# A change to a kernel

A Trainium2 kernel in Tile for eight cores. Each change is traced through the code before it is run; then its result is given, and at the end why.

## The inputs

From the reference program:

~~~python
kernel_name = 'mk_cond_seq_d1_seqx_r2_b22e02'
~~~

The reference program's inputs, by name, type and shape, before any split over the cores:

~~~text
x: bfloat16 [2, 2048, 576]
cond_1152: bfloat16 [2, 576]
L0_cond_W_qkv: bfloat16 [576, 1728]
L0_cond_b_qkv: bfloat16 [1728]
L0_cond_W_proj: bfloat16 [576, 576]
L0_cond_b_proj: bfloat16 [576]
L0_cond_W_fc1: bfloat16 [576, 2304]
L0_cond_b_fc1: bfloat16 [2304]
L0_cond_W_fc2: bfloat16 [2304, 576]
L0_cond_b_fc2: bfloat16 [576]
L0_cond_W_ada: bfloat16 [576, 3456]
L0_cond_b_ada: bfloat16 [3456]
~~~

## The kernel

This version passes the check below.

~~~python
import concourse.bass as bass
import concourse.tile as tile
from concourse import mybir
from concourse.masks import make_identity
from contextlib import ExitStack
BF = mybir.dt.bfloat16
F32 = mybir.dt.float32
ACT = mybir.ActivationFunctionType
ALU = mybir.AluOpType
B, L, C, H, D, FF = 2, 2048, 576, 16, 36, 2304
GROUPS = [list(range(8))]
KT = [(k * 128, min(128, C - k * 128)) for k in range(5)]
NS = 0.513
R = 64
EPS = 1e-6
def input_shard_spec():
    return {
        "x": (("core_a",), None, None),
        "cond_1152": (("core_a",), None),
    }
def kernel(tc, ins, outs):
    with ExitStack() as es:
        es.enter_context(tc.manual_schedule(engines={mybir.EngineType.PE, mybir.EngineType.Pool}))
        _body(tc, es, ins, outs)
class Misc:
    SWITCH = 218.0
    def __init__(self):
        self.tasks = []
        self.done = set()
        self.now = 0.0
        self.open = None
    def add(self, gen, tag=None, chain=None, cost=0.0, front=False):
        t = {"g": gen, "tag": tag, "chain": chain, "ready": 0.0, "cost": cost}
        if front:
            self.tasks.insert(front - 1, t)
        else:
            self.tasks.append(t)
    def left(self):
        return sum(max(0.0, t["cost"]) for t in self.tasks)
    def _pick(self, force):
        if self.open is not None:
            return self.open
        seen = set()
        best = None
        for t in self.tasks:
            if t["chain"] not in seen or t["chain"] is None:
                if t["ready"] <= self.now:
                    return t
                if best is None or t["ready"] < best["ready"]:
                    best = t
            seen.add(t["chain"])
        if force and best is not None:
            self.now = max(self.now, best["ready"])
            return best
        return None
    def step(self, force=False):
        t = self._pick(force)
        if t is None:
            return None
        try:
            v = next(t["g"])
        except StopIteration:
            self.tasks.remove(t)
            if t["tag"]:
                self.done.add(t["tag"])
            self.open = None
            return 0.0
        if isinstance(v, tuple):
            t["ready"] = self.now + v[1]
            self.open = None
            return 0.0
        self.open = t
        t["cost"] -= v
        self.now += v
        return v
    def run(self, budget):
        spent = 0.0
        while spent < budget:
            v = self.step()
            if v is None:
                break
            spent += v
        if spent:
            self.now += self.SWITCH
        return spent
    def need(self, tag):
        while tag not in self.done:
            assert self.step(force=True) is not None
    def seg(self, tag, n=1):
        t = next((t for t in self.tasks if t["tag"] == tag), None)
        while t is not None and n:
            v = next(t["g"], None)
            if v is None:
                self.tasks.remove(t)
                self.done.add(tag)
                return
            if isinstance(v, tuple):
                n -= 1
    def drain(self):
        while self.tasks:
            self.step(force=True)
def _body(tc, es, ins, outs):
    nc = tc.nc
    ec = es.enter_context
    x, cond, out = ins["x"], ins["cond_1152"], outs[0]
    w_qkv, b_qkv = ins["L0_cond_W_qkv"], ins["L0_cond_b_qkv"]
    w_proj, b_proj = ins["L0_cond_W_proj"], ins["L0_cond_b_proj"]
    w_fc1, b_fc1 = ins["L0_cond_W_fc1"], ins["L0_cond_b_fc1"]
    w_fc2, b_fc2 = ins["L0_cond_W_fc2"], ins["L0_cond_b_fc2"]
    w_ada, b_ada = ins["L0_cond_W_ada"], ins["L0_cond_b_ada"]
    cp = ec(tc.sbuf_pool(name="const", bufs=1))
    wk = ec(tc.sbuf_pool(name="work", bufs=2))
    ovA = ec(tc.sbuf_pool(name="ovA", bufs=1))
    ovB = ec(tc.sbuf_pool(name="ovB", bufs=1))
    ovX = ec(tc.sbuf_pool(name="ovX", bufs=1))
    psS = ec(tc.psum_pool(name="psS", bufs=2))
    psA = ec(tc.psum_pool(name="psA", bufs=1))
    psM = ec(tc.psum_pool(name="psM", bufs=2))
    def kn_aug(k):
        return 128 if k < 4 else 65
    def load_ktiled(dst, w, b, c0, c1, eng):
        eng.dma_start(out=dst[:, 0:4, :], in_=w[0:512, c0:c1].rearrange("(k p) c -> p k c", p=128))
        eng.dma_start(out=dst[0:64, 4, :], in_=w[512:576, c0:c1])
        eng.dma_start(out=dst[64:65, 4, :], in_=b[c0:c1].rearrange("(o c) -> o c", o=1))
    ET = mybir.EngineType
    start = ExitStack()
    start.enter_context(tc.manual_schedule(engines={ET.PE, ET.Pool, ET.DVE, ET.Activation, ET.SP}))
    ident = cp.tile([128, 128], BF, name="ident")
    make_identity(nc, ident[:])
    crow = cp.tile([1, C], BF, name="crow")
    nc.sync.dma_start(out=crow[:], in_=cond[:, :])
    wadaA = ovA.tile([128, 5, 2, C], BF, name="wadaA", offset=0)
    wadaB = ovB.tile([128, 5, 4, C], BF, name="wadaB", offset=0)
    def ada_w(kn, k, sec, c0, c1):
        return wadaA[0:kn, k, sec, c0:c1] if sec < 2 else wadaB[0:kn, k, sec - 2, c0:c1]
    xT = [cp.tile([128, 5, 512], BF, name=f"xT{rc}") for rc in range(4)]
    xr = [ovX.tile([128, 4, C], BF, name=f"xr{rc}", offset=4608 * rc) for rc in range(4)]
    def load_xr(rc, eng):
        eng.dma_start(out=xr[rc][:], in_=x[0, rc * 512:(rc + 1) * 512, :].rearrange("(t p) c -> p t c", p=128))
    def load_xT(rc, eng):
        rows = slice(rc * 512, (rc + 1) * 512)
        eng.dma_start_transpose(xT[rc][:, 0:4, :], x[0, rows, 0:512])
        eng.dma_start_transpose(xT[rc][:, 4:5, :], x[0, rows, 448:576])
    nc.sync.dma_start(out=xr[0][:, 0:2, :], in_=x[0, 0:256, :].rearrange("(t p) c -> p t c", p=128))
    wA = wadaA[:].rearrange("p k s c -> p k (s c)")
    nc.scalar.dma_start(out=wA[64:65, 4, :], in_=b_ada[0:1152].rearrange("(o c) -> o c", o=1))
    nc.scalar.dma_start(out=wA[0:64, 4, :], in_=w_ada[512:576, 0:1152])
    nc.scalar.dma_start(out=wA[:, 0:4, :], in_=w_ada[0:512, 0:1152].rearrange("(k p) c -> p k c", p=128))
    pid_s = nc.sync.partition_id()
    hg_s = nc.sync.snap(pid_s % 4)
    wraw = ovA.tile([128, 5, 3, 144], BF, name="wraw", offset=11520)
    braw = cp.tile([1, 3, 144], BF, name="braw")
    for s in range(3):
        c0 = hg_s * 144 + s * C
        nc.sync.dma_start(out=wraw[:, 0:4, s, :], in_=w_qkv[0:512, bass.ds(c0, 144)].rearrange("(k p) c -> p k c", p=128))
    nc.sync.dma_start(out=wraw[64:128, 4, :, :], in_=w_qkv[512:576, :].rearrange("p (s c) -> p s c", s=3)[:, :, bass.ds(hg_s * 144, 144)])
    nc.sync.dma_start(out=braw[:], in_=b_qkv[:].rearrange("(o s c) -> o s c", o=1, s=3)[:, :, bass.ds(hg_s * 144, 144)])
    pid_p = nc.gpsimd.partition_id()
    hg_p = nc.gpsimd.snap(pid_p % 4)
    zero = cp.tile([128, 512], BF, name="zero")
    nc.gpsimd.memset(zero[:], 0.0)
    onec = cp.tile([128, 1], BF, name="onec")
    nc.vector.memset(onec[:], 1.0)
    ones = cp.tile([1, 128], BF, name="ones")
    nc.vector.memset(ones[:], 1.0)
    twos = cp.tile([1, 64], BF, name="twos")
    nc.vector.memset(twos[:], 2.0)
    nhalf = cp.tile([128, 4], F32, name="nhalf")
    nc.vector.memset(nhalf[:], -0.5)
    wq = cp.tile([128, 5, 432], BF, name="wq")
    nc.vector.memset(wq[0:64, 4, :], 0.0)
    lcs = cp.tile([128, 4], BF, name="lcs")
    nc.vector.memset(lcs[:], -1.0)
    nc.vector.memset(lcs[:, 3:4], 0.0)
    lsh = cp.tile([128, 5, 4], BF, name="lsh")
    nc.vector.memset(lsh[:], 0.0)
    e3 = cp.tile([1, 4], BF, name="e3")
    nc.vector.memset(e3[:], 0.0)
    nc.vector.memset(e3[:, 3:4], 1.0)
    stg = [cp.tile([128, 8, 64], BF, name=f"stg{i}") for i in range(4)]
    for t in stg:
        nc.vector.memset(t[:, :, 36:64], 0.0)
        nc.vector.memset(t[:, 4:8, 36:37], 1.0)
    def pm():
        return psM.tile([128, 512], F32, name="pm", tag="pm")
    pc = pm()
    for k, (k0, kn) in enumerate(KT):
        nc.tensor.matmul(pc[0:kn, k:k + 1], crow[0:1, k0:k0 + kn], ones[0:1, 0:1], start=(k == 0), stop=True, skip_group_check=True)
    ccol = cp.tile([128, 5], F32, name="ccol")
    nc.vector.memset(ccol[:], 0.0)
    nc.vector.tensor_copy(ccol[:, 0:4], pc[:, 0:4])
    nc.vector.tensor_copy(ccol[0:64, 4:5], pc[0:64, 4:5])
    sg = cp.tile([128, 5], F32, name="sg")
    nc.scalar.activation(sg[:], ccol[:], ACT.Tanh, scale=0.5)
    for h in range(2):
        if h:
            nc.sync.dma_start(out=xr[0][:, 2:4, :], in_=x[0, 256:512, :].rearrange("(t p) c -> p t c", p=128))
        hs = slice(256 * h, 256 * h + 256)
        nc.sync.dma_start_transpose(xT[0][:, 0:4, hs], x[0, hs, 0:512])
        nc.sync.dma_start_transpose(xT[0][:, 4:5, hs], x[0, hs, 448:576])
    for rc in range(1, 4):
        load_xr(rc, nc.sync)
        load_xT(rc, nc.sync)
    nc.vector.tensor_scalar(sg[:], sg[:], 0.5, 0.5, ALU.mult, ALU.add)
    scol = cp.tile([128, 5], BF, name="scol")
    nc.vector.tensor_mul(scol[:], sg[:], ccol[:])
    nc.vector.memset(scol[64:65, 4:5], 1.0)
    nm2 = cp.tile([4, 1], F32, name="nm2")
    nc.vector.tensor_scalar(nm2[:], ident[0:4, 2:3], -1.0, None, ALU.mult)
    sbc = cp.tile([128, 5, 128], BF, name="sbc")
    v = cp.tile([128, 16, 4, 64], BF, name="v")
    nc.vector.memset(v[:, :, :, 36:64], 0.0)
    nc.vector.memset(v[:, :, :, 36:37], 1.0)
    def ada_cols(sec, tiles):
        pa = pm()
        for i, (j, o0, j0, jn) in enumerate(tiles):
            for k in range(5):
                nc.tensor.matmul(pa[o0:o0 + jn, j:j + 1], ada_w(kn_aug(k), k, sec, j0, j0 + jn), scol[0:kn_aug(k), k:k + 1],
                                 start=(i == 0 and k == 0), stop=(k == 4), skip_group_check=True)
        return pa
    MSA = [(k, 0, 128 * k, 128) for k in range(4)] + [(4, 64, 512, 64)]
    MLP = [(2 * b + h, 0, 288 * h + 128 * b, 128) for b in range(2) for h in range(2)] + [(4, 32 * h, 288 * h + 256, 32) for h in range(2)]
    aug = {}
    rsr = cp.tile([128, 16], F32, name="rsr")
    stt = {}
    def warm(n, late=False):
        pw = psA.tile([128, 512], F32, name="acc0") if late else psS.tile([128, 2, 512], F32, name="s")[:, 0, :]
        for _ in range(n):
            nc.tensor.matmul(pw[:, :], ident[:], zero[:], start=True, stop=True)
    mvs = {}
    junk = cp.tile([128, C], BF, name="junk")
    def mv_of(rc):
        if rc not in mvs:
            mvs[rc] = wk.tile([128, 4, 2], F32, name="mv1")
        return mvs[rc]
    def stats(rc, i0, i1):
        if rc not in stt:
            stt[rc] = wk.tile([128, 4, 12], F32, name="st1")
        for i in range(i0, i1):
            nc.vector.bn_stats(stt[rc][:, i, 0:6], xr[rc][:, i, 0:288])
            nc.vector.bn_stats(stt[rc][:, i, 6:12], xr[rc][:, i, 288:576])
    def aggr(rc, i0, i1):
        mv = mv_of(rc)
        for i in range(i0, i1):
            nc.vector.bn_aggr(mv[:, i, :], stt[rc][:, i, :])
    def stats_act(rc, i):
        mv = mv_of(rc)
        sm = wk.tile([128, 3], F32, name="sm")
        nc.scalar.activation(junk[:], xr[rc][:, i, :], ACT.Copy, accum_out=sm[:, 0:1])
        nc.scalar.activation(sm[:, 1:2], sm[:, 0:1], ACT.Copy, scale=-1.0 / C)
        nc.scalar.activation(mv[:, i, 0:1], sm[:, 0:1], ACT.Copy, scale=1.0 / C)
        nc.scalar.activation(junk[:], xr[rc][:, i, :], ACT.Square, bias=sm[:, 1:2], accum_out=sm[:, 2:3])
        nc.scalar.activation(mv[:, i, 1:2], sm[:, 2:3], ACT.Copy, scale=1.0 / C)
    ves = {}
    def stats_rs(rc, i0, i1):
        n = i1 - i0
        mv = mv_of(rc)
        ve = wk.tile([128, 4], F32, name="ve1")
        ves[rc] = ve
        nc.vector.tensor_scalar_add(ve[:, i0:i1], mv[:, i0:i1, 1], EPS)
        nc.gpsimd.tensor_tensor(rsr[:, 4 * rc + i0:4 * rc + i1], ve[:, i0:i1], nhalf[:, 0:n], ALU.pow)
        if (rc, i0) != (0, 2):
            aug[rc] = wk.tile([128, 4, 4], BF, name="aug")
        a = aug[rc]
        m = mv[:, i0:i1, 0:1]
        nc.vector.tensor_copy(a[:, i0:i1, 0:1], m)
        nc.vector.tensor_copy(a[:, i0:i1, 2:3], m)
        nc.vector.tensor_sub(a[:, i0:i1, 1:2], m, a[:, i0:i1, 0:1])
    def stats_std(rc, i0, i1):
        rs = rsr[:, 4 * rc + i0:4 * rc + i1]
        nc.vector.tensor_mul(aug[rc][:, i0:i1, 3:4], ves[rc][:, i0:i1].rearrange("p (a b) -> p a b", b=1), rs.rearrange("p (a b) -> p a b", b=1))
    def aug_rows(rc, i0, i1, e):
        pt = psM.tile([4, 4, 128], BF, name="pm", tag="pm")
        for i in range(i0, i1):
            nc.tensor.transpose(pt[:, i, :], aug[rc][:, i, :], ident[:])
        d = xT[rc][0:4, 4, 128 * i0:128 * i1], pt[:, i0:i1, :].rearrange("p a b -> p (a b)")
        if e == "a":
            nc.scalar.copy(*d)
        else:
            nc.vector.tensor_copy(*d)
    stats(0, 0, 2)
    aggr(0, 0, 2)
    stats_rs(0, 0, 2)
    stats_std(0, 0, 2)
    sc1 = cp.tile([128, 5], F32, name="sc1")
    warm(12)
    pa = ada_cols(1, MSA)
    nc.vector.tensor_scalar_add(sc1[:, 0:4], pa[:, 0:4], 1.0)
    nc.vector.tensor_scalar_add(sc1[64:128, 4:5], pa[64:128, 4:5], 1.0)
    pa = ada_cols(0, MSA)
    KR = [slice(0, 128)] * 4 + [slice(64, 128)]
    for k in (1, 3):
        nc.scalar.activation(wq[KR[k], k, :], wraw[KR[k], k, :, :].rearrange("p s c -> p (s c)"), ACT.Copy, scale=sc1[KR[k], k:k + 1])
    for k in (0, 2, 4):
        nc.vector.tensor_scalar(wq[KR[k], k, :], wraw[KR[k], k, :, :].rearrange("p s c -> p (s c)"), sc1[KR[k], k:k + 1], None, ALU.mult)
        if k == 0:
            nc.vector.tensor_copy(lsh[:, 0:4, 3], pa[:, 0:4])
            nc.vector.tensor_copy(lsh[64:128, 4, 3:4], pa[64:128, 4:5])
    warm(4)
    aug_rows(0, 0, 2, "a")
    pb = pm()
    nc.tensor.matmul(pb[0:4, 0:432], e3[:], braw[:].rearrange("p s c -> p (s c)"), start=True, stop=False)
    for k in range(5):
        nc.tensor.matmul(pb[0:4, 0:432], lsh[KR[k], k, :], wraw[KR[k], k, :, :].rearrange("p s c -> p (s c)"), start=False, stop=False)
    for i, k in enumerate((0, 1, 2, 3, 4)):
        nc.tensor.matmul(pb[0:4, 0:432], lcs[KR[k], :], wq[KR[k], k, :], start=False, stop=(i == 4))
    hi = cp.tile([4, 432], BF, name="hi")
    nc.vector.tensor_copy(hi[:], pb[0:4, 0:432])
    nc.vector.scalar_tensor_tensor(wq[0:4, 4, :], hi[:], nm2[:, 0:1], pb[0:4, 0:432], ALU.mult, ALU.add)
    load_ktiled(wadaB[:].rearrange("p k s c -> p k (s c)"), w_ada, b_ada, 1152, 3456, nc.sync)
    xown = cp.tile([128, 8, 288], BF, name="xown")
    wproj = cp.tile([128, 5, C], BF, name="wproj")
    load_ktiled(wproj, w_proj, b_proj, 0, C, nc.sync)
    w1 = cp.tile([128, 5, FF], BF, name="w1")
    for hf in range(2):
        nc.sync.dma_start(out=w1[:, hf:4:2, :], in_=w_fc1[288 * hf:288 * hf + 256, :].rearrange("(k p) c -> p k c", p=128))
        nc.sync.dma_start(out=w1[32 * hf:32 * hf + 32, 4, :], in_=w_fc1[288 * hf + 256:288 * hf + 288, :])
    nc.sync.dma_start(out=w1[64:65, 4, :], in_=b_fc1[:].rearrange("(o c) -> o c", o=1))
    w2 = cp.tile([128, 18, C], BF, name="w2")
    nc.sync.dma_start(out=w2[:], in_=w_fc2[:, :].rearrange("(k p) c -> p k c", p=128))
    b2 = cp.tile([1, C], BF, name="b2")
    nc.sync.dma_start(out=b2[:], in_=b_fc2[:].rearrange("(o c) -> o c", o=1))
    pid_v = nc.vector.partition_id()
    b2_v = nc.vector.snap((pid_v // 4) * 2)
    b4_v = nc.vector.snap((pid_v // 4) * 4)
    ot = [cp.tile([R, 640], BF, name=f"ot{i}") for i in range(2)]
    h2s = [cp.tile([128, 5, R], BF, name=f"h2{i}") for i in range(2)]
    flag = cp.tile([1, 1], mybir.dt.int32, name="flag")
    fl = cp.tile([128, 16], BF, name="fl")
    fla = cp.tile([128, 8, 16], BF, name="fla")
    qk = cp.tile([128, 4, L], BF, name="qk")
    def proj_mm(t, dst, c0, c1, k0, k1):
        rc, i = t // 4, t % 4
        for k in range(k0, k1):
            nc.tensor.matmul(dst, xT[rc][:, k, i * 128:(i + 1) * 128], wq[:, k, c0:c1], start=(k == 0), stop=(k == 4), skip_group_check=True)
    def heads(ap):
        return ap.rearrange("p (h d) -> p h d", d=36)
    def put_qk(t, ps, h0, h1):
        nc.vector.tensor_scalar(stg[t % 4][:, h0:h1, 0:36], heads(ps), rsr[:, t:t + 1], None, ALU.mult)
    def put_v(t, ps, e):
        if e == "a":
            nc.scalar.activation(v[:, t, :, 0:36], heads(ps), ACT.Copy, scale=rsr[:, t:t + 1])
        else:
            nc.vector.tensor_scalar(v[:, t, :, 0:36], heads(ps), rsr[:, t:t + 1], None, ALU.mult)
    def cols(ts, m0, m1):
        n = len(ts)
        ps = psM.tile([128, m1 - m0, n, 128], BF, name="pm", tag="pm")
        for i, t in enumerate(ts):
            for m in range(m0, m1):
                nc.tensor.transpose(ps[:, m - m0, i, :], stg[t % 4][:, 2 * m:2 * m + 2, :].rearrange("p a d -> p (a d)"), ident[:])
        nc.vector.tensor_copy(qk[:, m0:m1, ts[0] * 128:(ts[0] + n) * 128], ps[:].rearrange("p m i c -> p m (i c)"))
    def att_s(s, kt):
        st = psS.tile([128, 2, 2, 256], F32, name="s")
        for p in range(2):
            for a in range(2):
                for t in range(2):
                    k0 = kt * 128 + 64 * t
                    nc.tensor.matmul(st[64 * t:64 * t + 64, a, p, :], qk[64 * a:64 * a + 64, 2 + p, k0:k0 + 64], qk[64 * a:64 * a + 64, p, s * 256:(s + 1) * 256],
                                     start=(p == 0), stop=True, skip_group_check=True)
        pr = wk.tile([128, 2, 2, 256], BF, name="pr", bufs=5)
        nc.scalar.activation(pr[:], st[:], ACT.Exp, scale=1.0 / 6.0)
        return pr
    def att_v(pr, kt, acc):
        for p in range(2):
            for a in range(2):
                for t in range(2):
                    nc.tensor.matmul(acc[t][64 * a:64 * a + 64, p, :], v[64 * t:64 * t + 64, kt, 2 * p + a, :], pr[64 * t:64 * t + 64, a, p, :],
                                     start=(kt == 0 and p == 0), stop=(kt == 15), skip_group_check=True)
    def att_sum(acc):
        o = wk.tile([128, 2, 256], F32, name="o", bufs=1)
        nc.vector.tensor_copy(o[:], acc[0][:])
        ob = wk.tile([128, 2, 256], BF, name="ob")
        nc.vector.tensor_add(ob[:], o[:], acc[1][:])
        return ob
    send = [ovX.tile([R, 8, 144], BF, name=f"send{i}", offset=2304 * i) for i in range(2)]
    recv = [ovX.tile([R, 8, 144], BF, name=f"recv{i}", offset=4608 + 2304 * i) for i in range(2)]
    rall = cp.tile([128, 8, 8], F32, name="rall")
    def att_end(s, ob):
        sd = send[s % 2]
        if isinstance(ob, list):
            pt = psM.tile([128, 2, 2, 128], F32, name="pm", tag="pm")
            for i, o in enumerate(ob):
                for p in range(2):
                    for j in range(2):
                        nc.tensor.matmul(pt[:, j, p, :], o[:, p, 128 * j:128 * j + 128], ident[:], start=(i == p == j == 0), stop=(i == 1), skip_group_check=True)
        else:
            pt = psM.tile([128, 2, 2, 128], BF, name="pm", tag="pm")
            for p in range(2):
                for j in range(2):
                    nc.tensor.transpose(pt[:, j, p, :], ob[:, p, 128 * j:128 * j + 128], ident[:])
        pv = pt[:].rearrange("q j p (a d) -> q (j p a) d", d=64)
        r = rall[:, s, :].rearrange("q (h o) -> q h o", o=1)
        nc.vector.reciprocal(r, pv[:, :, 36:37])
        for hh in range(2):
            hs = slice(64 * hh, 64 * hh + 64)
            so = sd[:].rearrange("q (j o) c -> q j o c", o=2)[:, bass.ds(b2_v, 2), hh, :].rearrange("q j (h d) -> q j h d", d=36)
            nc.vector.tensor_tensor(so, pv[hs, :, 0:36].rearrange("q (j h) d -> q j h d", j=2),
                                    r[hs].rearrange("q (j h) o -> q j h o", j=2).to_broadcast([R, 2, 4, 36]), ALU.mult)
    def exchange(s):
        sd, rv = send[s % 2], recv[s % 2]
        with tc.collective(replica_groups=GROUPS, shared_outs=[rv[:]], sems=1) as cc:
            (sem,) = cc.sems
            inc = cc.remote_dma_broadcast_einops(rv[:], sd[:], remote_sem=sem, rearrange="R p S c -> S p R c")
            cc.wait_inc(sem, inc, acquire=[rv[:]])
    g1 = cp.tile([128, C], BF, name="g1")
    g2 = cp.tile([128, 288], F32, name="g2")
    sh2 = cp.tile([128, 5], F32, name="sh2")
    sc2 = cp.tile([128, 5], F32, name="sc2")
    def late_weights():
        nc.vector.tensor_copy(sbc[:], scol[:].rearrange("p (k o) -> p k o", o=1).to_broadcast([128, 5, 128]))
        for hf in range(2):
            cs = slice(hf * 288, (hf + 1) * 288)
            pg = pm()
            for k in range(5):
                kn = kn_aug(k)
                nc.tensor.matmul(pg[:, 0:288], sbc[0:kn, k, :], ada_w(kn, k, 2, cs.start, cs.stop), start=(k == 0), stop=(k == 4))
            nc.vector.tensor_copy(g1[:, cs], pg[:, 0:288])
            yield 5 * 288 * NS
        for sec, dst, one in ((4, sc2, 1.0), (3, sh2, 0.0)):
            pa = ada_cols(sec, MLP)
            nc.vector.tensor_scalar_add(dst[:, 0:4], pa[:, 0:4], one)
            nc.vector.tensor_scalar_add(dst[0:64, 4:5], pa[0:64, 4:5], one)
            yield 1400
        pg = pm()
        for k in range(5):
            kn = kn_aug(k)
            for hf in range(2):
                nc.tensor.matmul(pg[64 * hf:64 * hf + 64, 0:288], sbc[0:kn, k, 0:64], ada_w(kn, k, 5, 288 * hf, 288 * hf + 288),
                                 start=(k == 0), stop=(k == 4), skip_group_check=True)
        nc.vector.tensor_copy(g2[:], pg[:, 0:288])
        yield 5 * 288 * NS
        for k in range(5):
            kn = kn_aug(k)
            nc.vector.tensor_mul(wproj[0:kn, k, :], wproj[0:kn, k, :], g1[0:kn, :])
            yield 1.0
    state = {"tail": False}
    MLP_COST = 7400.0
    def mlp(c, tail):
        q0 = 256 * c
        yield ("gap", 2200.0 if tail else 6500.0)
        o_ = ot[c % 2]
        nc.vector.tensor_copy(o_[:, 0:576].rearrange("p (r c) -> p r c", c=144), recv[c % 2][:, bass.ds(b4_v, 4), :])
        pt = psM.tile([128, 5, R], BF, name="pm", tag="pm")
        for k in range(5):
            nc.tensor.transpose(pt[:, k, :], o_[:, k * 128:(k + 1) * 128], ident[0:R, 0:R])
        oT = wk.tile([128, 5, R], BF, name="oT")
        nc.vector.tensor_copy(oT[:], pt[:])
        x1 = ovA.tile([128, 288], F32, name=f"x1{c % 2}", offset=9216 + 1152 * (c % 2))
        st = wk.tile([128, 12], F32, name="st2")
        yield 200.0
        yield ("gap", 900.0)
        pp = pm()
        for k in range(5):
            kn = kn_aug(k)
            for hf in range(2):
                nc.tensor.matmul(pp[64 * hf:64 * hf + 64, 0:288], oT[0:kn, k, :], wproj[0:kn, k, 288 * hf:288 * hf + 288],
                                 start=(k == 0), stop=(k == 4), skip_group_check=True)
        nc.vector.tensor_add(x1[:], pp[:, 0:288], xown[:, c, :])
        nc.vector.bn_stats(st[:, 0:6], x1[:])
        nc.vector.tensor_copy(st[0:64, 6:12], st[64:128, 0:6])
        nc.vector.tensor_copy(st[64:128, 6:12], st[0:64, 0:6])
        mv = wk.tile([128, 2], F32, name="mv2")
        nc.vector.bn_aggr(mv[:], st[:])
        ve = wk.tile([128, 1], F32, name="ve2")
        nc.vector.tensor_scalar_add(ve[:], mv[:, 1:2], EPS)
        rs = wk.tile([128, 1], F32, name="rs2")
        nc.gpsimd.tensor_tensor(rs[:], ve[:], nhalf[:, 0:1], ALU.pow)
        xm = wk.tile([128, 288], BF, name="xm")
        nc.vector.tensor_scalar(xm[:], x1[:], mv[:, 0:1], rs[:, 0:1], ALU.subtract, ALU.mult)
        yield 5 * 288 * NS
        yield ("gap", 2600.0)
        pt = psM.tile([128, 3, 128], BF, name="pm", tag="pm")
        h2 = h2s[c % 2]
        for b in range(3):
            n = 32 if b == 2 else 128
            nc.tensor.transpose(pt[0:n, b, :], xm[:, 128 * b:128 * b + n], ident[:])
        for k in range(6):
            o0 = 32 if k == 5 else 0
            n = 128 if k < 4 else 32
            src = pt[0:n, k // 2, 64 * (k % 2):64 * (k % 2) + 64]
            j = min(k, 4)
            a = h2[o0:o0 + n, j, :], src, sc2[o0:o0 + n, j:j + 1], sh2[o0:o0 + n, j:j + 1]
            nc.vector.tensor_scalar(*a, ALU.mult, ALU.add)
        g = ovA.tile([128, 18, R], BF, name=f"g{c % 2}", offset=4608 * (c % 2))
        yield 200.0
        yield ("gap", 1100.0)
        tl = state["tail"]
        for f0, n in ((0, 6), (6, 6), (12, 6)):
            w = n * R
            pf = psS.tile([128, 2, 512], F32, name="s")[:, 0, :] if tl and f0 == 6 else pm()
            for i in range(n):
                for k in range(5):
                    kn = kn_aug(k)
                    nc.tensor.matmul(pf[:, i * R:(i + 1) * R], w1[0:kn, k, (f0 + i) * 128:(f0 + i + 1) * 128], h2[0:kn, k, :],
                                     start=(k == 0 and i == 0), stop=(k == 4), skip_group_check=True)
                if i % 2 and i < n - 1:
                    yield 350.0
            gd = g[:, f0:f0 + n, :].rearrange("p a b -> p (a b)")
            xb = wk.tile([128, 384], BF, name="xb")
            if tl:
                nc.scalar.activation(gd, pf[:, 0:w], ACT.Gelu_apprx_tanh)
            else:
                nc.vector.tensor_copy(xb[:], pf[:, 0:w])
                t = wk.tile([128, 384], BF, name="t")
                nc.vector.tensor_mul(t[:], xb[:], xb[:])
                nc.vector.tensor_scalar(t[:], t[:], 0.7978845608 * 0.044715, 0.7978845608, ALU.mult, ALU.add)
                nc.vector.tensor_mul(t[:], t[:], xb[:])
                th = wk.tile([128, 384], BF, name="th")
                nc.scalar.activation(th[:], t[:], ACT.Tanh)
                nc.vector.scalar_tensor_tensor(gd, th[:], 1.0, xb[:], ALU.add, ALU.mult)
            yield 350.0
            yield ("gap", 0.0)
        if tail:
            guard_reduce()
        yield ("gap", 1500.0)
        y = wk.tile([128, 288], BF, name="y")
        py = psS.tile([128, 2, 512], F32, name="s")[:, 0, :] if tl else pm()
        for k in range(18):
            for hf in range(2):
                nc.tensor.matmul(py[64 * hf:64 * hf + 64, 0:288], g[:, k, :], w2[:, k, hf * 288:(hf + 1) * 288], start=(k == 0), stop=False, skip_group_check=True)
            if k % 4 == 3:
                yield 4 * 288 * NS
                if tl:
                    yield ("gap", 0.0)
        for hf in range(2):
            nc.tensor.matmul(py[64 * hf:64 * hf + 64, 0:288], (ones if tl else twos)[:, 0:64], b2[:, hf * 288:(hf + 1) * 288], start=False, stop=True, skip_group_check=True)
        yt = wk.tile([128, 288], F32, name="yt")
        nc.vector.scalar_tensor_tensor(yt[:], py[:, 0:288], 1.0 if tl else 0.5, g2[:], ALU.mult, ALU.mult)
        nc.vector.tensor_add(y[:], yt[:], x1[:])
        yield 3 * 288 * NS
        ev = ovB.tile([128, 8, 288], BF, name=f"every{c % 2}", offset=4608 * (c % 2))
        with tc.collective(replica_groups=GROUPS, shared_outs=[ev[:]], sems=1) as cc:
            (sem,) = cc.sems
            inc = cc.remote_dma_broadcast_einops(ev[:], y[:], remote_sem=sem, repeat="R p c -> S p R c")
            cc.wait_inc(sem, inc, acquire=[ev[:]])
        for b in range(2):
            for hf in range(2):
                e = nc.scalar if tail and hf else nc.sync
                e.dma_start(out=out[b, q0:q0 + 256, hf * 288:(hf + 1) * 288].rearrange("(t p) f -> p t f", p=64),
                            in_=ev[64 * hf:64 * hf + 64, 4 * b:4 * b + 4, :])
    LO, HI = 1e-25, 1e25
    def guard_send():
        rr = rall[:].rearrange("q s h -> q (s h)")
        ok = wk.tile([128, 64], F32, name="ok", bufs=1)
        nc.vector.tensor_scalar(ok[:], rr, LO, None, ALU.is_ge)
        nc.vector.scalar_tensor_tensor(ok[:], rr, HI, ok[:], ALU.is_le, ALU.mult)
        okm = wk.tile([128, 1], F32, name="okm", bufs=1)
        nc.vector.tensor_reduce(okm[:], ok[:], mybir.AxisListType.X, ALU.min)
        nc.vector.tensor_copy(fl[:], okm[:].to_broadcast([128, 16]))
    def guard_reduce():
        m = wk.tile([128, 1], F32, name="flm", bufs=1)
        nc.vector.tensor_reduce(m[:], fla[:].rearrange("p r c -> p (r c)"), mybir.AxisListType.X, ALU.min)
        mb = wk.tile([128, 1], BF, name="flb", bufs=1)
        nc.vector.tensor_copy(mb[:], m[:])
        ps = pm()
        nc.tensor.matmul(ps[0:1, 0:1], mb[:], onec[:], start=True, stop=True)
        nc.vector.tensor_scalar(flag[:], ps[0:1, 0:1], 127.5, None, ALU.is_lt)
    def exchange_flags():
        with tc.collective(replica_groups=GROUPS, shared_outs=[fla[:]], sems=1) as cc:
            (sem,) = cc.sems
            inc = cc.remote_dma_broadcast_einops(fla[:], fl[:], remote_sem=sem, repeat="R p c -> S p R c")
            cc.wait_inc(sem, inc, acquire=[fla[:]])
    def again():
        mx = wk.tile([128, 4, 16, 2], F32, name="mx", bufs=1)
        for t in range(16):
            for h in range(4):
                a, p = h % 2, h // 2
                for c in range(2):
                    ps = psS.tile([128, 2, 512], F32, name="s")
                    for j in range(2):
                        k0 = 1024 * c + 512 * j
                        nc.tensor.matmul(ps[:, j, :], qk[64 * a:64 * a + 64, p, t * 128:(t + 1) * 128], qk[64 * a:64 * a + 64, 2 + p, k0:k0 + 512], start=True, stop=True)
                    nc.vector.tensor_reduce(mx[:, h, t, c:c + 1], ps[:].rearrange("p a b -> p (a b)"), mybir.AxisListType.X, ALU.max)
        nm = wk.tile([128, 4, 16], F32, name="nm", bufs=1)
        nc.vector.tensor_tensor(nm[:], mx[:, :, :, 0], mx[:, :, :, 1], ALU.max)
        nb = wk.tile([128, 64], BF, name="nb", bufs=1)
        nc.vector.tensor_scalar(nb[:], nm[:].rearrange("p a b -> p (a b)"), -1.0, None, ALU.mult)
        pt = psM.tile([64, 128], BF, name="pm", tag="pm")
        nc.tensor.transpose(pt[:], nb[:], ident[:])
        nT = wk.tile([64, 128], BF, name="nT", bufs=1)
        nc.vector.tensor_copy(nT[:], pt[:])
        for h in range(4):
            a, p = h % 2, h // 2
            nc.sync.dma_start(out=qk[64 * a + 36:64 * a + 37, p, :].rearrange("o (t l) -> o t l", l=128), in_=nT[16 * h:16 * h + 16, :])
        for s in range(8):
            acc = [psA.tile([128, 2, 256], F32, name=f"acc{t}") for t in range(2)]
            for kt in range(16):
                att_v(att_s(s, kt), kt, acc)
            att_end(s, att_sum(acc))
            exchange(s)
            for _ in mlp(s, False):
                pass
    M = Misc()
    def one(fn, cost):
        def gen():
            fn()
            yield cost
        return gen()
    def bank(i):
        return pm() if i < 2 else psA.tile([128, 512], F32, name=f"acc{i - 2}")
    banks = [bank(i) for i in range(4)]
    for t in range(2):
        proj_mm(t, banks[t][:, 0:432], 0, 432, 0, 4)
    stats(0, 2, 3)
    stats_act(0, 3)
    for t in range(2):
        proj_mm(t, banks[t][:, 0:432], 0, 432, 4, 5)
        put_qk(t, banks[t][:, 0:288], 0, 8)
    aggr(0, 2, 3)
    stats_rs(0, 2, 4)
    for t in range(2, 4):
        proj_mm(t, banks[t][:, 0:432], 0, 432, 0, 4)
    stats(1, 0, 1)
    stats_std(0, 2, 4)
    stats_act(1, 2)
    put_v(0, banks[0][:, 288:432], "a")
    put_v(1, banks[1][:, 288:432], "a")
    cols((0,), 0, 4)
    cols((1,), 0, 4)
    stats(1, 1, 2)
    aggr(1, 0, 2)
    stats_act(1, 3)
    aug_rows(0, 2, 4, "a")
    xq = x[0].rearrange("(c q) f -> q c f", c=8)
    for hf in range(2):
        nc.gpsimd.dma_start(out=xown[64 * hf:64 * hf + 64, :, :], in_=xq[bass.ds(hg_p * R, R), :, 288 * hf:288 * hf + 288])
    def first_rows():
        for t in range(2, 4):
            proj_mm(t, banks[t][:, 0:432], 0, 432, 4, 5)
            put_qk(t, banks[t][:, 0:288], 0, 8)
            put_v(t, banks[t][:, 288:432], "a")
        stats_rs(1, 0, 4)
        cols((2,), 0, 4)
        cols((3,), 0, 4)
        for t in send:
            nc.gpsimd.memset(t[:], 0.0)
    for t in ot:
        nc.vector.memset(t[:, 576:640], 0.0)
        nc.vector.memset(t[:, 576:577], 1.0)
    for t in h2s:
        nc.vector.memset(t[64:65, 4, :], 1.0)
    def kv_tile(t):
        if t % 4 == 0:
            stats_std(t // 4, 0, 4)
            aug_rows(t // 4, 0, 4, "v")
        ps = pm()
        proj_mm(t, ps[:, 0:288], 144, 432, 0, 4)
        proj_mm(t, ps[:, 0:288], 144, 432, 4, 5)
        put_qk(t, ps[:, 0:144], 4, 8)
        put_v(t, ps[:, 144:288], "v")
        rc, i = t // 4 + 1, t % 4
        if rc < 4:
            if i < 3:
                stats(rc, i, i + 1)
                aggr(rc, i, i + 1)
            else:
                stats_rs(rc, 0, 4)
            if i == 1:
                stats_act(rc, 3)
    def q_tiles(ts):
        def gen():
            ps = pm()
            for i, t in enumerate(ts):
                proj_mm(t, ps[:, 144 * i:144 * i + 144], 0, 144, 0, 5)
                yield 5 * 144 * NS
            for i, t in enumerate(ts):
                put_qk(t, ps[:, 144 * i:144 * i + 144], 0, 4)
            yield ("gap", 1200.0)
            cols(ts, 0, 2)
            yield 400.0
        return gen()
    M.add(one(first_rows, 1200.0), "t3", cost=1200)
    for t in range(4, 16, 2):
        if t > 4:
            M.add(one(lambda t=t: cols((t - 2, t - 1), 2, 4), 270.0), f"t{t - 1}", cost=270)
        for u in (t, t + 1):
            M.add(one(lambda u=u: kv_tile(u), 5 * 288 * NS), f"k{u}", cost=5 * 288 * NS)
    M.add(one(lambda: cols((14, 15), 2, 4), 270.0), "t15", cost=270)
    for t in range(2):
        M.done.add(f"t{t}")
    for t in range(4, 16, 3):
        M.add(q_tiles((t, t + 1, t + 2)), f"q{t}", chain="q", cost=1500)
    M.add(late_weights(), "late", cost=5500)
    def q_need(s):
        t = 2 * s + 1
        return f"q{4 + (t - 4) // 3 * 3}" if t >= 4 else f"t{t}"
    def share(per):
        avail, best = M.left(), None
        for s in range(max(0, (per - 4) // 8), 8):
            t = 8 * (s + 1) + 4
            if f"mlp{s}" in M.done or any(k["tag"] == f"mlp{s}" for k in M.tasks):
                continue
            if t > 63:
                break
            r = (avail - KEEP) / max(1, t - per)
            best = r if best is None else min(best, r)
            avail += MLP_COST
        r = (avail - TAIL) / (64 - per)
        return max(200.0, r if best is None else min(best, r))
    def beside(per, owed):
        if per < 6:
            return 0.0, owed
        rate = share(per)
        spent = M.run(rate + owed)
        return spent, max(-400.0, min(400.0, owed + rate - spent))
    TAIL, KEEP = 5000.0, 4000.0
    owed = 0.0
    pend, acc = [], None
    for per in range(64):
        if per % 8 == 0:
            M.need(q_need(per // 8))
        slots = [((2 * per + i) // 16, (2 * per + i) % 16) for i in range(2)]
        new = []
        for (s, kt) in slots:
            M.need(f"t{kt | 1}")
            new.append((s, kt, att_s(s, kt)))
        early = per >= 8 and pend and pend[0][1] == 0
        if early:
            spent, owed = beside(per, owed)
        for (s, kt, pr) in pend:
            if kt == 0:
                acc = [psA.tile([128, 2, 256], F32, name=f"acc{t}") for t in range(2)]
            att_v(pr, kt, acc)
            if kt == 15:
                ob = att_sum(acc)
                def fin(s=s, ob=ob):
                    yield ("gap", 1500.0)
                    att_end(s, ob)
                    yield 300.0
                    exchange(s)
                    M.add(mlp(s, False), f"mlp{s}", chain=f"mlp{s % 2}", cost=MLP_COST)
                M.add(fin(), chain="end", cost=300, front=1)
        pend = new
        M.now += 1050.0
        if per < 8:
            M.need(f"t{min(15, 2 * per + 3)}")
            if 0 < per < 6:
                M.need(f"k{2 * per + 5}")
            if per == 5:
                start.close()
        if not early:
            spent, owed = beside(per, owed)
        M.now += max(0.0, 760.0 - spent)
    for (s, kt, pr) in pend:
        att_v(pr, kt, acc)
    state["tail"] = True
    ob = [wk.tile([128, 2, 256], BF, name="ob") for _ in range(2)]
    nc.vector.tensor_copy(ob[0][:], acc[0][:])
    nc.scalar.copy(ob[1][:], acc[1][:])
    gd = wk.tile([1, 4], BF, name="gd", bufs=1)
    nc.scalar.activation(gd[:], ob[1][0:1, 0, 0:4], ACT.Gelu_apprx_tanh)
    M.run(800.0)
    att_end(7, ob)
    exchange(7)
    guard_send()
    exchange_flags()
    M.add(mlp(7, True), "mlp7")
    M.seg("mlp7")
    warm(5, True)
    M.seg("mlp6")
    warm(5, True)
    M.seg("mlp7")
    M.seg("mlp6")
    M.seg("mlp7")
    M.seg("mlp6", 5)
    M.seg("mlp7")
    M.seg("mlp6", 9)
    M.seg("mlp7", 99)
    M.drain()
    bad = nc.values_load(flag[0:1, 0:1], min_val=0, max_val=1)
    with tc.If(bad > 0):
        again()
~~~

## The check

Each version is built for the chip and then run in the instruction-level simulator with its race detector on. The run must end, and the outputs must be finite and agree with the reference within bounds. A version can fail by a data race, a semaphore race, a deadlock, NaN or inf, wrong values, a read of memory that it has not written, or a refusal by the build. The simulator fills memory that was never written with NaN and refuses most reads of bytes that still belong to an earlier tile. Tile gives a tile its slot at its first write; tiles of one tag take their slots in the order in which the code first writes them, while other ready work may be reordered; a deadlock over slots is found when the kernel is built. The race detector takes semaphore waits and drains, with what follows from them, as order. Queue order serves between TensorE's matmuls and transposes, except in the row-tile case below; on another engine it does not order a compute instruction's write after an earlier compute instruction's read, whatever the distance. It also counts as data races, when nothing orders them, two engines on one PSUM bank and 32-partition quadrant, reads included; two matmuls from different row tiles of one tiling mode into one bank and quadrant; and two Pool instructions in which different Q7 cores both read or both write the same 16 partitions, the cores being counted from each operand's start partition. A wait on an engine's compute instruction covers its earlier compute instructions. Most reads of SBUF or PSUM bytes last written under another tensor's name are refused, padding included.

## Change 1, to the kernel above

~~~diff
--- before.py
+++ after.py
@@ -434,12 +434,28 @@
             nc.vector.tensor_mul(wproj[0:kn, k, :], wproj[0:kn, k, :], g1[0:kn, :])
             yield 1.0
     state = {"tail": False}
+    later, mid = [], []
+    def later_act():
+        for t in later:
+            next(t)
+            mid.append(t)
+        later.clear()
+    def later_vec():
+        for t in mid:
+            next(t)
+        mid.clear()
+    def flush():
+        later_vec()
+        later_act()
+        later_vec()
     MLP_COST = 7400.0
     def mlp(c, tail):
         q0 = 256 * c
-        yield ("gap", 2200.0 if tail else 6500.0)
+        yield ("gap", 2200.0 if tail else 6000.0)
         o_ = ot[c % 2]
         nc.vector.tensor_copy(o_[:, 0:576].rearrange("p (r c) -> p r c", c=144), recv[c % 2][:, bass.ds(b4_v, 4), :])
+        yield 1.0
+        yield ("gap", 500.0)
         pt = psM.tile([128, 5, R], BF, name="pm", tag="pm")
         for k in range(5):
             nc.tensor.transpose(pt[:, k, :], o_[:, k * 128:(k + 1) * 128], ident[0:R, 0:R])
@@ -448,7 +464,7 @@
         x1 = ovA.tile([128, 288], F32, name=f"x1{c % 2}", offset=9216 + 1152 * (c % 2))
         st = wk.tile([128, 12], F32, name="st2")
         yield 200.0
-        yield ("gap", 900.0)
+        yield ("gap", 700.0)
         pp = pm()
         for k in range(5):
             kn = kn_aug(k)
@@ -465,10 +481,12 @@
         nc.vector.tensor_scalar_add(ve[:], mv[:, 1:2], EPS)
         rs = wk.tile([128, 1], F32, name="rs2")
         nc.gpsimd.tensor_tensor(rs[:], ve[:], nhalf[:, 0:1], ALU.pow)
+        yield 5 * 288 * NS
+        yield ("gap", 2000.0)
         xm = wk.tile([128, 288], BF, name="xm")
         nc.vector.tensor_scalar(xm[:], x1[:], mv[:, 0:1], rs[:, 0:1], ALU.subtract, ALU.mult)
-        yield 5 * 288 * NS
-        yield ("gap", 2600.0)
+        yield 1.0
+        yield ("gap", 600.0)
         pt = psM.tile([128, 3, 128], BF, name="pm", tag="pm")
         h2 = h2s[c % 2]
         for b in range(3):
@@ -483,7 +501,7 @@
             nc.vector.tensor_scalar(*a, ALU.mult, ALU.add)
         g = ovA.tile([128, 18, R], BF, name=f"g{c % 2}", offset=4608 * (c % 2))
         yield 200.0
-        yield ("gap", 1100.0)
+        yield ("gap", 1500.0)
         tl = state["tail"]
         for f0, n in ((0, 6), (6, 6), (12, 6)):
             w = n * R
@@ -496,23 +514,29 @@
                 if i % 2 and i < n - 1:
                     yield 350.0
             gd = g[:, f0:f0 + n, :].rearrange("p a b -> p (a b)")
-            xb = wk.tile([128, 384], BF, name="xb")
+            xb = wk.tile([128, 384], BF, name="xb", bufs=4)
             if tl:
                 nc.scalar.activation(gd, pf[:, 0:w], ACT.Gelu_apprx_tanh)
             else:
                 nc.vector.tensor_copy(xb[:], pf[:, 0:w])
-                t = wk.tile([128, 384], BF, name="t")
+                t = wk.tile([128, 384], BF, name="t", bufs=4)
                 nc.vector.tensor_mul(t[:], xb[:], xb[:])
                 nc.vector.tensor_scalar(t[:], t[:], 0.7978845608 * 0.044715, 0.7978845608, ALU.mult, ALU.add)
                 nc.vector.tensor_mul(t[:], t[:], xb[:])
-                th = wk.tile([128, 384], BF, name="th")
-                nc.scalar.activation(th[:], t[:], ACT.Tanh)
-                nc.vector.scalar_tensor_tensor(gd, th[:], 1.0, xb[:], ALU.add, ALU.mult)
+                def gelu(gd=gd, t=t, xb=xb):
+                    th = wk.tile([128, 384], BF, name="th")
+                    nc.scalar.activation(th[:], t[:], ACT.Tanh)
+                    yield
+                    nc.vector.scalar_tensor_tensor(gd, th[:], 1.0, xb[:], ALU.add, ALU.mult)
+                    yield
+                later.append(gelu())
             yield 350.0
             yield ("gap", 0.0)
         if tail:
             guard_reduce()
-        yield ("gap", 1500.0)
+        yield ("gap", 1000.0 if tl else 3000.0)
+        if not tl:
+            flush()
         y = wk.tile([128, 288], BF, name="y")
         py = psS.tile([128, 2, 512], F32, name="s")[:, 0, :] if tl else pm()
         for k in range(18):
@@ -714,6 +738,8 @@
         for (s, kt) in slots:
             M.need(f"t{kt | 1}")
             new.append((s, kt, att_s(s, kt)))
+            if kt % 2 == 0:
+                later_act()
         early = per >= 8 and pend and pend[0][1] == 0
         if early:
             spent, owed = beside(per, owed)
@@ -736,13 +762,13 @@
             M.need(f"t{min(15, 2 * per + 3)}")
             if 0 < per < 6:
                 M.need(f"k{2 * per + 5}")
-            if per == 5:
-                start.close()
         if not early:
             spent, owed = beside(per, owed)
+        later_vec()
         M.now += max(0.0, 760.0 - spent)
     for (s, kt, pr) in pend:
         att_v(pr, kt, acc)
+    flush()
     state["tail"] = True
     ob = [wk.tile([128, 2, 256], BF, name="ob") for _ in range(2)]
     nc.vector.tensor_copy(ob[0][:], acc[0][:])
@@ -754,19 +780,24 @@
     exchange(7)
     guard_send()
     exchange_flags()
+    M.seg("mlp5", 99)
     M.add(mlp(7, True), "mlp7")
     M.seg("mlp7")
     warm(5, True)
     M.seg("mlp6")
     warm(5, True)
+    M.seg("mlp7", 2)
+    M.seg("mlp6")
     M.seg("mlp7")
     M.seg("mlp6")
+    M.seg("mlp6")
     M.seg("mlp7")
-    M.seg("mlp6", 5)
+    M.seg("mlp6", 3)
     M.seg("mlp7")
     M.seg("mlp6", 9)
     M.seg("mlp7", 99)
     M.drain()
+    start.close()
     bad = nc.values_load(flag[0:1, 0:1], min_val=0, max_val=1)
     with tc.If(bad > 0):
         again()
~~~

### Trace

**Step 1. Hunks in order.**
- Lists `later` and `mid`, with `later_act`, `later_vec` and `flush`. They touch no memory themselves; they advance generators.
- `mlp` head: the first gap becomes 6000, and a new yield plus gap 500 falls between the `ot` copy and the transposes. The next gap is 700.
- `xm` moves behind a gap of 2000, so `mv2`, `rs2` and `x1` live across it. The gap before the transposes is 600, and the gap before fc1 is 1500.
- `xb` and `t` take `bufs=4`. Tanh (`th`, 2 slots) and the write of `g` move into the generator `gelu`.
- A gap of 3000 (1000 if `tl`), then `flush()` if not `tl`.
- Main loop: `later_act()` after the even `kt`, `later_vec()` after `beside`, and `flush()` after the last `att_v`.
- `start.close()` moves from `per == 5` to after `M.drain()`, so DVE, Activation and SP stay in code order throughout.
- Tail: `M.seg("mlp5", 99)` and other segment counts.

**Step 2. Generator protocol.** `gelu` yields twice. `later_act` calls `next` once (Tanh, first yield) and moves it to `mid`; `later_vec` calls `next` once more (the write of `g`, second yield). No third `next` occurs, so StopIteration never escapes. `gd`, `t` and `xb` are default arguments, so late binding does not mix groups.

**Step 3. Is `g` complete before fc2 reads it?** For `tl` False the reader is `g[:, k, :]` in the loop over 18. Just before it stands `if not tl: flush()`: `later_vec` empties `mid`, `later_act` moves the rest over, and `later_vec` empties that. All three groups are therefore written in code order before the first fc2 matmul. For `tl` True the Gelu writes `gd` directly. `tl` is read once per mlp, so an mlp begun before the tail still flushes. In `again()` the tail state is True, so nothing is deferred inside the If.

**Step 4. Slots of `xb` and `t`, now that DVE is in order.** A fifth `xb` written on DVE before the first group's final `scalar_tensor_tensor` would block DVE on itself. A group appended in `beside` of period p has its Tanh at p+1 and its DVE part at the end of p+1, after that period's `beside`. So only two consecutive `beside` calls count. A first append can cost as little as about 350, and each further one 1050; five need about 4550. `share` is about 1250 at per 6 ((11500-4000)/6, no mlp yet) and about 700 to 1000 later. Two budgets plus 400 owed plus overshoot give about 3300, so at most about four are open.

At per 63 the divisor is 1, and with about 9000 left the rate may be 4000. mlp6 enters the list near per 57 and has gaps of 6000+500+700+2000+600+1500, about 11300, before fc1. A period advances `now` by about 2000, so mlp6 is not in fc1 before about per 64. mlp5 alone can add three. Four slots suffice.

**Step 5. `th` has two slots; can three Tanh stand before their readers?** In a flush with three entries, the third Tanh waits for the first DVE part. That part sits on another engine, and nothing before it on DVE needs ACT work after the third Tanh. In the loop the same holds: between `later_act` and `later_vec`, `att_v` uses `pr` tiles of the previous period, `att_s` uses PSUM freed by earlier Exps, and `beside` takes `pm` tiles whose earlier readers stand before them in code. This could stall, but it closes no cycle.

**Step 6. Longer in-order DVE/ACT/SP.** Code order must free each slot before its reuse, at least where the old tile's last access and the new tile's first write are on one in-order engine. `mv2`, `rs2`, `st2`, `oT` and `xm` have two slots. Chains `mlp0`/`mlp1` allow one open mlp each, hence two. mlp7 has no chain, but `M.seg("mlp5", 99)` finishes mlp5 first, leaving mlp6 and mlp7. `pr` holds 4 of 5. `pm` is held over plain yields only while `M.open` pins the task; at a tuple yield it has been consumed. In the tail, `psS` holds at most `py` of one mlp and one tile of the other, two in all. All cores run the same code order, so the collectives meet in one order. The instructions hidden in `tc.collective` are not printed.

**Step 7. Moved reads.** `recv[c % 2]` is read by the `ot` copy, before the new gap. exchange(c+2) comes 16 periods later, about 32000 ns. An mlp needs about 14300 of gaps plus 7400 of work, so mlp5 copies `recv[1]` long before exchange(7). Outside `again()`, `ot[c % 2]` is written again only by mlp c+2, after mlp c. The write of `xm` reads `rs` from Pool, `x1` in `ovA` at 9216 on, and `mv`, none of them rewritten by the other parity. `g` at 0 and 4608 (2304 bytes each) does not reach `x1`.

**Step 8. Tail counts.** mlp6 has at most 6+3+1+4 = 14 tuple yields. Its segments total 1+1+1+1+3+9 = 16, so it ends. mlp7 ends with 99. `tasks` is empty, so `drain` never meets a stale `M.open`. `start.close()` still precedes `tc.If`, as the If saw it before.

**Step 9. SBUF.** Growth is 4 × 768 = 3072 bytes per partition. With 32-byte padding, const is 122944, the overlays are 15840 + 23040 + 18432 = 57312, and work was 27328. The sum of 207584 becomes 210656. The Trainium skill's SBUF page gives about 208 KiB usable. About 2,200 remain, so it fits, though narrowly.

**Step 10. Operands and races.** The new code adds no kind of instruction: Tanh goes SBUF to SBUF on ACT, and `scalar_tensor_tensor` is all SBUF from partition 0. `th` to `g` and `t` to `th` are Tile tiles, whose cross-engine order Tile inserts. No PSUM read was deferred, since `xb` is still copied from `pf` at once.

**Step 11. Weighing.** No fault was found. The riskiest new access is the deferred write of `g`, closed by `flush()` before fc2. Next is the `xb` slot count, held by four slots and `later_vec()` in each period, and then the thin SBUF margin. The forecast is that the version passes, with a slot deadlock as the likeliest alternative.

Verdict before the run: it passes the check (chance of passing: 77 in 100).

### Result

The version passed the check.

## Why change 1 passed

A near version deadlocked:

~~~text
concourse.bass_interp.DeadlockException: Deadlock detected!
Tile x11_4641 (needed by I-4664, InstTensorTensor from kernel.py::474) is waiting for a slot of tag 'offset=10368 bytes=1152 bufs=1 align_bytes=32' of pool 'ovA' (bufs=1); all of that tag's slots are held by x11_4366.
If the tiles on a line above must be live at the same time, raise bufs= for their tag or give some of them another tag.
If tiles on the same bytes must be live at the same time, give one of them other bytes, for example with offset= or a larger ring window.
[cut]
~~~

From that version to this one:

~~~diff
--- before.py
+++ after.py
@@ -781,4 +781,5 @@
     guard_send()
     exchange_flags()
+    M.seg("mlp5", 99)
     M.add(mlp(7, True), "mlp7")
     M.seg("mlp7")
~~~

The place that could most easily break is the single slot of `x1`: `name=f"x1{c % 2}", offset=9216 + 1152 * (c % 2)`. mlp5 and mlp7 share it, at 9216 + 1152 = 10368. mlp5 holds it until `nc.vector.tensor_add(y[:], yt[:], x1[:])`, after its fc2. mlp7 is added without a chain, and `M.seg` selects by tag alone, so nothing but code order makes mlp5 finish first. The change keeps DVE in code order until `start.close()` after `M.drain()`.

`M.seg("mlp5", 99)` before `M.add(mlp(7, True), "mlp7")` runs any unfinished mlp5 to its end, so the last read of the old tile precedes mlp7's write.

The near version lacks only that line. Its message has x11_4641 waiting for tag 'offset=10368 bytes=1152', held by x11_4366. Line 474 is the write of `x1`, and the chains leave only mlp5 and mlp7 able to overlap on this tile, so the waiter is mlp7's `nc.vector.tensor_add(x1[:], pp[:, 0:288], xown[:, c, :])` and the holder mlp5's tile, whose release lies later on the same in-order queue. The rule comes from the code and the message. That build gave no program. In the earlier kernel DVE left manual order at `per == 5` and the printed gaps before fc2 were shorter (12600 against 14300).

On a chip. No chip run of this version is shown, and a pass in the simulator leaves that open.

The trace in hindsight. The forecast was right. Step 6 decided it with "`M.seg("mlp5", 99)` finishes mlp5 first", but listed the two-slot work tags and not the one-slot `x1`, the tag that deadlocked in the near version. Step 7 tested `x1` only against "the other parity"; the dangerous pair is the same parity, mlp5 and mlp7.

Step 4 is false in "about 1250 at per 6": `share` takes a minimum. With the step's own 11500 left, s = 6 gives (11500 + 6 × 7400 − 4000) / 54, about 961. The smaller budget favours its conclusion. The 11500 and the costs there are estimates.

Step 3 is too broad in "an mlp begun before the tail still flushes": `tl = state["tail"]` is read just before fc1, so an mlp begun earlier that reaches fc1 in the tail takes the direct Gelu and skips the flush, harmlessly, since it defers nothing.

Steps 8 and 9 recount correctly: 14 yields against 16, and 210656 bytes. The pass settles the doubts over `xb`, `th` and space in this build.

To carry over. When a change keeps an engine in code order for longer or lengthens software-pipelined tasks, check for each one-slot tile that the earlier task's last read is emitted before the later task's first write, above all where a tail drives tasks by tag and bypasses their chain.
